# A change to a kernel

A Trainium2 kernel in raw Bass. Each change is traced through the code before it is run; then its result is given, and at the end why.

## The inputs

From the reference program:

~~~python
kernel_name = 'mk_conv_preact_d1_conv_nhwc192_6e5b9d'
_drawn_inputs = setup_inputs
def setup_inputs(seed: int = 0):
    np.random.seed(seed)
    _w = jnp.asarray
    def _rec_inputs():
        import jax
        import jax.numpy as jnp
        _gk = jax.random.key(seed)
        x = -4.65e-05 + 0.9999 * jax.random.normal(jax.random.fold_in(_gk, 1), (4, 256, 256, 192), jnp.float32)
        return x
    x = _rec_inputs()
    def _L0_conv_setup():
        import jax, jax.numpy as jnp
        import numpy as np
        WS = 8
        DR = 2
        HD = 32
        NHEAD = 6
        C = 192
        SHIFT = WS // 2
        DP = WS // DR
        NQ = WS * WS
        NK = DP * DP
        def _rel_index():
            coords = np.array([[i, j] for i in range(WS) for j in range(WS)])
            idx = coords[:, None, :] - coords[None, :, :] + WS - 1
            idx = idx[:, :WS * WS // DR // DR, :]
            return idx
        def _shift_mask(nh, nw):
            p, r, s = (WS, DR, WS - SHIFT)
            m = np.zeros((nh, nw, p, p, p // r, p // r), dtype=bool)
            m[-1, :, :s, :, s // r:, :] = True
            m[-1, :, s:, :, :s // r, :] = True
            m[:, -1, :, :s, :, s // r:] = True
            m[:, -1, :, s:, :, :s // r] = True
            return m.reshape(1, 1, nh * nw, p * p, (p // r) ** 2)
        key = jax.random.key(seed)
        ks = jax.random.split(key, 10)
        d = {}
        d['x'] = jax.random.normal(ks[0], (4, 256, 256, C), dtype=jnp.float32)
        sc = C ** (-0.5)
        d['Wq'] = jax.random.normal(ks[1], (C, C), dtype=jnp.float32) * sc
        d['bq'] = jax.random.normal(ks[2], (C,), dtype=jnp.float32) * 0.01
        d['Wk'] = jax.random.normal(ks[3], (C, C), dtype=jnp.float32) * sc
        d['bk'] = jax.random.normal(ks[4], (C,), dtype=jnp.float32) * 0.01
        d['Wv'] = jax.random.normal(ks[5], (C, C), dtype=jnp.float32) * sc
        d['bv'] = jax.random.normal(ks[6], (C,), dtype=jnp.float32) * 0.01
        d['Wo'] = jax.random.normal(ks[7], (C, C), dtype=jnp.float32) * sc
        d['bo'] = jax.random.normal(ks[8], (C,), dtype=jnp.float32) * 0.01
        d['rel_table'] = jax.random.normal(ks[9], (NHEAD, 2 * WS - 1, 2 * WS - 1), dtype=jnp.float32) * 0.02
        return d
    _L0_conv_all = _L0_conv_setup()
    _L0_conv_in = {k: v for k, v in _L0_conv_all.items() if k in ('Wq', 'bq', 'Wk', 'bk', 'Wv', 'bv', 'Wo', 'bo', 'rel_table', )}
    del _L0_conv_all
    return {
        "x": x,
        "L0_conv_Wq": _L0_conv_in["Wq"],
        "L0_conv_bq": _L0_conv_in["bq"],
        "L0_conv_Wk": _L0_conv_in["Wk"],
        "L0_conv_bk": _L0_conv_in["bk"],
        "L0_conv_Wv": _L0_conv_in["Wv"],
        "L0_conv_bv": _L0_conv_in["bv"],
        "L0_conv_Wo": _L0_conv_in["Wo"],
        "L0_conv_bo": _L0_conv_in["bo"],
        "L0_conv_rel_table": _L0_conv_in["rel_table"],
    }
def setup_inputs(seed=0):
    import zlib
    import numpy as np
    out = dict(_drawn_inputs(seed))
    spreads = {}
    factors = {'L0_conv_bq': 54.664,
     'L0_conv_bk': 64.0,
     'L0_conv_bv': 7.232,
     'L0_conv_bo': 7.412,
     'L0_conv_rel_table': 8.0}
    for name, (base, spread) in spreads.items():
        noise = np.random.default_rng([zlib.crc32(name.encode()), seed]).standard_normal(out[name].shape)
        drawn = base * np.exp(spread * noise) if base else spread * noise
        out[name] = jnp.asarray(drawn.astype(out[name].dtype))
    for name, factor in factors.items():
        out[name] = (out[name] * factor).astype(out[name].dtype)
    return out
~~~

## The kernel

This version passes the check below. Parts that the changes do not touch are left out, as marked.

~~~python
import numpy as np
import concourse.bass as bass
from concourse import mybir
from contextlib import ExitStack
F32 = mybir.dt.float32
F16 = mybir.dt.float16
ALU = mybir.AluOpType
ACT = mybir.ActivationFunctionType
AX = mybir.AxisListType
B, H, W, C = 4, 256, 256, 192
WS, SHIFT = 8, 4
HEADS, HD = 6, 32
NQ, NK = WS * WS, (WS // 2) ** 2
GROUPS, GC = 32, 6
EPS = 1e-5
ROWS = H // WS
WB = 8
BLOCKS = W // WS // WB
TOK = WB * NQ
CA, CB = 128, C - 128
HA, HB = CA // HD, CB // HD
KEYS = WB * NK
# ... lines 23 to 29 stand in the diff
            return ctx.enter_context(nc.sbuf_tensor(name, shape, dt))
        def sem(name):
            return ctx.enter_context(nc.semaphore(name))
        x_in = [sb(f"x_in{j}", [128, 4, C]) for j in range(BLOCKS)]
# ... lines 34 to 52 stand in the diff
        mask_left = sb("mask_left", [128, 128], F16)
        mask_left_last = sb("mask_left_last", [128, 128], F16)
        bias32 = sb("bias32", [128, HEADS, NK])
        bias16 = sb("bias16", [128, HEADS, NK], F16)
# ... lines 57 to 68 left out
        pick = sb("pick", [128, 2, GROUPS])
        picked = sb("picked", [128, 4, GROUPS])
        norm = sb("norm", [128, 4])
# ... lines 72 to 78 stand in the diff
        s_bias = sem("s_bias")
        s_x = [sem(f"s_x{j}") for j in range(BLOCKS)]
        s_o = [sem(f"s_o{j}") for j in range(BLOCKS)]
# ... lines 82 to 94 stand in the diff
            return 2 * (1 if j < BLOCKS - 1 else 2) * (4 if last_row else 1)
        def counted(j, b, rows, full=0):
            usual, last = dmas(j, False), dmas(j, True)
            return 16 * usual * (b * ROWS + rows) + 16 * (last - usual) * (b + full)
        def stat_source(b, i):
            return bass.AP(tensor=x.tensor, offset=(b * H * W + i * ST) * C, ap=[[H * W // 128 * C, 128], [1, ST * C]])
        def pieces(dram, tile, b, i, j, last_row):
# ... lines 102 to 109 left out
                                      tile[4 * cx + cy:4 * (cx + ncx) - 3 + (3 if step == 1 else cy):step,
                                           2 * dy:2 * dy + 2, :].rearrange("p a c -> p (a c)")))
            assert len(found) == dmas(j, last_row)
# ... lines 113 to 123 stand in the diff
                    sp.dma_start(near, far).then_inc(s_x[j], 16)
            def store(b, i, j, last_row):
                found = pieces(out, x_out[j], b, i, j, last_row)
                for far, near in found:
                    sp.dma_start(far, near).then_inc(s_o[j], 16)
            for k in range(2):
                sp.dma_start(stat_x[k][:].rearrange("p t c -> p (t c)"), stat_source(0, k)).then_inc(s_stat[k], 16)
            with sp.Fori(1, ROWS // 2) as i:
                for k in range(2):
                    sp.wait_ge(v_stat[k], i)
# ... lines 134 to 137 left out
            for half in range(2):
                for m in range(4):
                    for cx in range(4):
                        for n1 in range(2):
# ... lines 142 to 145 left out
                            sp.dma_start(bias32[p:p + 4, :, 8 * n1:8 * n1 + 8], far).then_inc(s_bias, 16)
            def rows(b, with_stats):
                if with_stats:
                    sp.wait_ge(v_stat[0], b * ROWS + ROWS // 2)
                    sp.dma_start(stat_x[0][:].rearrange("p t c -> p (t c)"), stat_source(b + 1, 0)).then_inc(s_stat[0], 16)
                with sp.Fori(0, ROWS - 2) as i:
                    for j in range(BLOCKS):
                        sp.wait_ge(v_added[j], 2 * (b * ROWS + i + 1))
                        store(b, i, j, False)
                        load(b, i + 1, j, False)
                    if with_stats:
                        sp.wait_ge(v_stat[0], b * ROWS + i + 1 + ROWS // 2)
# ... lines 158 to 160 left out
                for j in range(BLOCKS):
                    sp.wait_ge(v_added[j], 2 * (b * ROWS + i + 1))
                    store(b, i, j, False)
                    load(b, i + 1, j, True)
                if with_stats:
                    sp.wait_ge(v_stat[0], b * ROWS + i + 1 + ROWS // 2)
                    sp.dma_start(stat_x[0][:].rearrange("p t c -> p (t c)"),
                                 stat_source(b + 1, i + 1)).then_inc(s_stat[0], 16)
                for j in range(BLOCKS):
                    sp.wait_ge(v_added[j], 2 * (b * ROWS + ROWS))
# ... lines 171 to 176 left out
            for j in range(BLOCKS):
                sp.wait_ge(s_o[j], counted(j, B, 0))
        @block.gpsimd
        def _(pool):
            steps = [0]
            def done(ins):
                steps[0] += 1
                ins.then_inc(s_setup_p, 1)
                pool.wait_ge(s_setup_p, steps[0])
            def select(view, pattern, base, cm, op, fill):
                done(nc.gpsimd.affine_select(out=view, in_=view, compare_op=op, fill=fill, base=base,
                                             pattern=pattern, channel_multiplier=cm))
            done(nc.gpsimd.memset(ident[:], 0.0))
            select(ident[:], [[-1, 128]], 0, 1, ALU.not_equal, 1.0)
            done(nc.gpsimd.memset(head_mask[:], 1.0))
            select(head_mask[:], [[-HD, HEADS]], 0, 1, ALU.is_ge, 0.0)
            select(head_mask[:], [[HD, HEADS]], HD - 1, -1, ALU.is_ge, 0.0)
# ... lines 194 to 200 stand in the diff
                    v = v[:, 1:2, :]
                for off in (0, 64):
                    select(v, [[0, v.shape[1]], [-1, 64]], -off, 1, ALU.not_equal, fill)
# ... lines 204 to 215 stand in the diff
            def done(ins):
# ... lines 217 to 227 stand in the diff
                return last
            with dve.Fori(0, ROWS // 2) as i:
# ... lines 230 to 242 left out
            cm = col_mask[:].rearrange("p h (x z) -> p h x z", x=2)
            done(nc.vector.tensor_scalar(rm[:, :, 0], rm[:, :, 0], top[:, 2:3], None, ALU.add))
# ... lines 245 to 250 stand in the diff
                done(nc.vector.tensor_copy(high, source))
                done(nc.vector.tensor_tensor(low, source, high, ALU.subtract))
            nc.vector.tensor_copy(bias16[64:128], bias16_low[64:128]).then_inc(s_setup, 1)
            def normalisation(b):
                count = [0]
                def link(ins):
                    count[0] += 1
                    ins.then_inc(v_chain, 1)
                    dve.wait_ge(v_chain, 11 * b + count[0])
                dve.wait_ge(v_stat[1], ROWS // 2)
                dve.wait_ge(v_stat[0], ROWS // 2 + b * ROWS)
                nc.vector.memset(norm_b[:], 0.0)
                for g in range(GROUPS):
                    last = nc.vector.bn_aggr(part[:, g, :], stats[:, g].rearrange("p r s -> p (r s)"))
                last.then_inc(v_part, 1)
                dve.wait_ge(v_part, b + 1)
                dve.wait_ge(p_mean, b + 1)
# ... lines 268 to 270 left out
                nc.vector.tensor_tensor(group_tmp[:], group_tmp[:], part[:, :, 1], ALU.add).then_inc(v_dev, 1)
                dve.wait_ge(p_var, b + 1)
                nc.vector.tensor_tensor(spread[:], ps[:, BV + 1, GROUPS:2 * GROUPS], half_eps[:], ALU.add).then_inc(v_var, 1)
# ... lines 274 to 278 left out
                nc.vector.tensor_tensor(norm_b[:], norm[:, 0:2], norm[:, 2:4], ALU.mult).then_inc(v_norm, 1)
            def pool_keys(n, j, arrived):
                dve.wait_ge(s_x[j], arrived)
                dve.wait_ge(v_pool, n)
                nc.vector.tensor_tensor(pool_dx[:], x_in[j][:, 0:4:2, :], x_in[j][:, 1:4:2, :], ALU.max).then_inc(v_pool1, 1)
# ... lines 284 to 313 stand in the diff
                dve.wait_ge(v_sum, n + 1)
                dve.wait_ge(v_probs, n)
                nc.vector.reciprocal(inverse[:], total[:]).then_inc(v_inv, 1)
                dve.wait_ge(v_inv, n + 1)
                nc.vector.tensor_tensor(flat, flat, inverse[:, :, None].to_broadcast(wide), ALU.mult).then_inc(v_probs, 1)
            def add_input(n, j, stored):
# ... lines 320 to 350 stand in the diff
            with dve.Fori(0, B - 1) as b:
                image(b, True)
# ... lines 353 to 426 stand in the diff
            with act.Fori(0, B) as b:
                image(b)
        @block.tensor
# ... lines 430 to 465 stand in the diff
                if rho is not None:
                    flat = row_mask[:].rearrange("p v h n -> p (v h n)")
                    for g in range(PAIRS):
                        mm(o[:, g, :], mask_left[:], flat[:, bass.ds(rho * HK, HK)], False, False)
                if j == BLOCKS - 1:
# ... lines 471 to 514 stand in the diff
                    n = (b * ROWS + i) * BLOCKS + j
                    more = not (last_row and j == BLOCKS - 1)
# ... lines 517 to 533 stand in the diff
                            score(n + 1, 1, nj)
                        elif nj:
                            score(n + 1, None, nj)
                        else:
                            score(n + 1, (i + 2) // ROWS, nj)
                    project_out(n)
# ... lines 540 to 558 stand in the diff
_INS = ["x", "Wq", "bq", "Wk", "bk", "Wv", "bv", "Wo", "bo"]
def kernel(**inputs):
# ... lines 561 to 572 left out
~~~

## The check

Each version is built for the chip and then run in the instruction-level simulator with its race detector on. The run must end, and the outputs must be finite and agree with the reference within bounds. A version can fail by a data race, a semaphore race, a deadlock, NaN or inf, wrong values, a read of memory that it has not written, or a refusal by the build. The simulator fills memory that was never written with NaN and refuses most reads of bytes that still belong to an earlier tile. The race detector takes semaphore waits and drains, with what follows from them, as order. Queue order serves between TensorE's matmuls and transposes, except in the row-tile case below; on another engine it does not order a compute instruction's write after an earlier compute instruction's read, whatever the distance. It also counts as data races, when nothing orders them, two engines on one PSUM bank and 32-partition quadrant, reads included; two matmuls from different row tiles of one tiling mode into one bank and quadrant; and two Pool instructions in which different Q7 cores both read or both write the same 16 partitions, the cores being counted from each operand's start partition. A wait on an engine's compute instruction covers its earlier compute instructions. Most reads of SBUF or PSUM bytes last written under another tensor's name are refused, padding included.

## Change 1, to the kernel above

~~~diff
--- before.py
+++ after.py
@@ -23,7 +23,10 @@
 HK = HEADS * NK
 PAIRS = WB // 2
 ST = H * W // 128 // ROWS
-BIG = 16384.0
+UP = 16.0
+SCALE = HD ** -0.5
+BIG = 32768.0
+SELECT_DVE = (3, 7)
 def attention_kernel(nc, x, wq, bq, wk, bk, wv, bv, wo, bo, flipped_table, out):
     with ExitStack() as ctx:
         def sb(name, shape, dt=F32):
@@ -34,19 +37,31 @@
         x_out = [sb(f"x_out{j}", [128, 4, C]) for j in range(BLOCKS)]
         pool_dx = sb("pool_dx", [128, 2, C])
         pooled = sb("pooled", [128, C])
-        xn_a, xn_b = sb("xn_a", [CA, TOK]), sb("xn_b", [CB + 1, TOK])
-        xd_a, xd_b = sb("xd_a", [CA, KEYS]), sb("xd_b", [CB + 1, KEYS])
-        q_a, q_b = sb("q_a", [CA, TOK]), sb("q_b", [CB, TOK])
-        kbd_a, kbd_b = sb("kbd_a", [CA, WB, HA, NK]), sb("kbd_b", [CB, WB, HB, NK])
-        vbt_a, vbt_b = sb("vbt_a", [CA, WB, HEADS, NK]), sb("vbt_b", [CB, WB, HEADS, NK])
-        vbd = sb("vbd", [HK, WB, C])
+        z_a, z_b = sb("z_a", [CA, TOK]), sb("z_b", [CB, TOK])
+        zd_a, zd_b = sb("zd_a", [CA, KEYS]), sb("zd_b", [CB, KEYS])
+        xh_a, xl_a, xs_b = (sb(n, [128, TOK], F16) for n in ("xh_a", "xl_a", "xs_b"))
+        dh_a, dl_a, ds_b = (sb(n, [128, KEYS], F16) for n in ("dh_a", "dl_a", "ds_b"))
+        qh_a, ql_a, qs_b = (sb(n, [128, TOK], F16) for n in ("qh_a", "ql_a", "qs_b"))
+        ks_a, ks_b = (sb(n, [128, 2, KEYS], F16) for n in ("ks_a", "ks_b"))
+        kbd_a = sb("kbd_a", [128, 2, WB, HA, NK], F16)
+        kbd_b = sb("kbd_b", [128, 2, WB, HB, NK], F16)
+        v16 = sb("v16", [KEYS, 2, C], F16)
+        vbd = sb("vbd", [HK, WB, 2, C], F16)
         scores = sb("scores", [128, PAIRS, HEADS, NK])
         top = sb("top", [128, PAIRS * HEADS])
         total = sb("total", [128, PAIRS * HEADS])
         inverse = sb("inverse", [128, PAIRS * HEADS])
-        probs_t = sb("probs_t", [HK, TOK])
-        at_a, at_b = sb("at_a", [CA, TOK]), sb("at_b", [CB + 1, TOK])
-        weights = {n: (sb(f"w{n}_a", [CA, C]), sb(f"w{n}_b", [CB + 1, C])) for n in "qkvo"}
+        ph, pl = (sb(n, [HK, TOK], F16) for n in ("ph", "pl"))
+        ah_a, al_a, as_b = (sb(n, [128, TOK], F16) for n in ("ah_a", "al_a", "as_b"))
+        w16 = {n: sb(f"w16_{n}", [128, 4, C + (CB if n == "k" else 0)], F16) for n in "qkvo"}
+        w32_a, w32_b = sb("w32_a", [128, C]), sb("w32_b", [128, C])
+        qk_bias = sb("qk_bias", [128, 4])
+        row_bias32 = sb("row_bias32", [1, 2, C])
+        row_bias = sb("row_bias", [128, 2, C], F16)
+        ones_vectors = sb("ones_vectors", [128, 2, 128], F16)
+        mask_a = sb("mask_a", [128, HA, NK], F16)
+        mask_b = sb("mask_b", [128, HB, NK], F16)
+        spread_w = sb("spread_w", [128, WB, 2 * 80 + 48], F16)
         ident = sb("ident", [128, 128])
         head_mask = sb("head_mask", [128, HEADS])
         two_ident = sb("two_ident", [128, 128], F16)
@@ -72,7 +87,8 @@
         norm_b = sb("norm_b", [128, 2])
         ps = ctx.enter_context(nc.psum_tensor("ps", [128, 8, 512], F32))
         BX, BQ, BK, BS, BV = 0, 2, 4, 5, 6
-        s_const = sem("s_const")
+        s_weight, s_vector = sem("s_weight"), sem("s_vector")
+        s_split = sem("s_split")
         s_setup = sem("s_setup")
         s_setup_p = sem("s_setup_p")
         s_setup_v = sem("s_setup_v")
@@ -82,13 +98,15 @@
         s_stat = [sem(f"s_stat{k}") for k in range(2)]
         v_stat = [sem(f"v_stat{k}") for k in range(2)]
         v_added = [sem(f"v_added{j}") for j in range(BLOCKS)]
-        (p_xt, p_kx, p_q, p_kv, p_s, p_vt, p_pt, p_av, p_wo, p_mean, p_var) = [
-            sem(n) for n in "p_xt p_kx p_q p_kv p_s p_vt p_pt p_av p_wo p_mean p_var".split()]
-        (a_xn, a_xd, a_q, a_vt, a_exp, a_pt, a_av) = [
-            sem(n) for n in "a_xn a_xd a_q a_vt a_exp a_pt a_av".split()]
-        (v_pool1, v_pool, v_kv, v_vt, v_max, v_sub, v_sum, v_inv, v_probs, v_part, v_dev, v_var, v_norm,
-         v_chain) = [sem(n) for n in ("v_pool1 v_pool v_kv v_vt v_max v_sub v_sum v_inv v_probs v_part "
-                                      "v_dev v_var v_norm v_chain").split()]
+        (p_kx, p_xt, p_kv, p_qa, p_q, p_s, p_sel, p_pt, p_av, p_wo, p_mean, p_var) = [
+            sem(n) for n in "p_kx p_xt p_kv p_qa p_q p_s p_sel p_pt p_av p_wo p_mean p_var".split()]
+        (a_zd, a_z, a_kv, a_qa, a_qb, a_sel, a_exp, a_pt, a_ava, a_avb) = [
+            sem(n) for n in "a_zd a_z a_kv a_qa a_qb a_sel a_exp a_pt a_ava a_avb".split()]
+        (v_pool1, v_pool, v_dh, v_xh, v_ks, v_kbd, v_v, v_q, v_sel, v_max, v_sub, v_sum, v_inv, v_probs, v_pt,
+         v_av, v_part, v_dev, v_var, v_norm, v_chain) = [
+            sem(n) for n in ("v_pool1 v_pool v_dh v_xh v_ks v_kbd v_v v_q v_sel v_max v_sub v_sum v_inv v_probs "
+                             "v_pt v_av v_part v_dev v_var v_norm v_chain").split()]
+        g_dl, g_xl = sem("g_dl"), sem("g_xl")
         g_rstd = sem("g_rstd")
         block = ctx.enter_context(nc.Block())
         def dmas(j, last_row):
@@ -113,11 +131,19 @@
             return found
         @block.sync
         def _(sp):
-            for n, w, bb in (("q", wq, bq), ("k", wk, bk), ("v", wv, bv), ("o", wo, bo)):
-                wa, wb = weights[n]
-                sp.dma_start(wa[:], w[0:CA, :]).then_inc(s_const, 16)
-                sp.dma_start(wb[0:CB, :], w[CA:C, :]).then_inc(s_const, 16)
-                sp.dma_start(wb[CB:CB + 1, :], bb.rearrange("(a c) -> a c", a=1)).then_inc(s_const, 16)
+            for k, w in enumerate((wq, wk, wv, wo)):
+                if k:
+                    sp.wait_ge(s_split, k)
+                sp.dma_start(w32_a[:], w[0:CA, :]).then_inc(s_weight, 16)
+                for half in (0, CB):
+                    sp.dma_start(w32_b[half:half + CB, :], w[CA:C, :]).then_inc(s_weight, 16)
+            for k, w in enumerate((bq, bk)):
+                column = w.rearrange("(c a) -> c a", a=1)
+                sp.dma_start(qk_bias[:, 2 * k:2 * k + 1], column[0:CA]).then_inc(s_vector, 16)
+                for half in (0, CB):
+                    sp.dma_start(qk_bias[half:half + CB, 2 * k + 1:2 * k + 2], column[CA:C]).then_inc(s_vector, 16)
+            for k, w in enumerate((bv, bo)):
+                sp.dma_start(row_bias32[:, k, :], w.rearrange("(a c) -> a c", a=1)).then_inc(s_vector, 16)
             def load(b, i, j, last_row):
                 found = pieces(x, x_in[j], b, i, j, last_row)
                 for far, near in found:
@@ -194,7 +220,7 @@
             done(nc.gpsimd.memset(pick[:], 1.0))
             select(pick[:], [[CA, 2], [-GC, GROUPS]], 0, 1, ALU.is_ge, 0.0)
             select(pick[:], [[-CA, 2], [GC, GROUPS]], GC - 1, -1, ALU.is_ge, 0.0)
-            for t, fill in ((two_ident, 1.0), (mask_left, BIG), (mask_left_last, BIG)):
+            for t, fill in ((two_ident, UP * UP), (mask_left, BIG), (mask_left_last, BIG)):
                 done(nc.gpsimd.memset(t[:], 0.0))
                 v = t[:].rearrange("p (a q) -> p a q", a=2)
                 if t is mask_left_last:
@@ -204,12 +230,27 @@
             for t, kv, bit in ((row_mask[:, 1], "y", 1), (col_mask[:], "x", 0)):
                 done(nc.gpsimd.memset(t, 0.0))
             done(nc.gpsimd.memset(row_mask[:, 0], 0.0))
+            done(nc.gpsimd.memset(spread_w[:], 0.0))
+            select(spread_w[:, :, 80:96], [[-NK, WB], [-1, NK]], 0, 1, ALU.not_equal, 1.0)
+            done(nc.gpsimd.memset(ones_vectors[:], 0.0))
+            for k, one in enumerate((1.0, UP)):
+                for r in (0, 32):
+                    done(nc.gpsimd.memset(ones_vectors[r:r + 1, k, :], one))
             done(nc.gpsimd.memset(averager[:], 1.0 / 128))
             done(nc.gpsimd.memset(power[:], -0.5))
             nc.gpsimd.memset(half_eps[:], EPS).then_inc(s_setup, 1)
+            def low_parts(n):
+                pool.wait_ge(v_dh, n + 1)
+                nc.gpsimd.tensor_tensor(dl_a[:], zd_a[:], dh_a[:], ALU.subtract)
+                nc.gpsimd.tensor_tensor(ds_b[CB:128, :], zd_b[:], ds_b[0:CB, :], ALU.subtract).then_inc(g_dl, 1)
+                pool.wait_ge(v_xh, n + 1)
+                nc.gpsimd.tensor_tensor(xl_a[:], z_a[:], xh_a[:], ALU.subtract)
+                nc.gpsimd.tensor_tensor(xs_b[CB:128, :], z_b[:], xs_b[0:CB, :], ALU.subtract).then_inc(g_xl, 1)
             with pool.Fori(0, B) as b:
                 pool.wait_ge(v_var, b + 1)
                 nc.gpsimd.tensor_tensor(group_mv[:, 1, :], spread[:], power[:], ALU.pow).then_inc(g_rstd, 1)
+                with pool.Fori(0, ROWS * BLOCKS) as n:
+                    low_parts(b * (ROWS * BLOCKS) + n)
         @block.vector
         def _(dve):
             steps = [0]
@@ -217,11 +258,27 @@
                 steps[0] += 1
                 ins.then_inc(s_setup_v, 1)
                 dve.wait_ge(s_setup_v, steps[0])
-            done(nc.vector.memset(xn_b[CB:CB + 1, :], 1.0))
-            done(nc.vector.memset(xd_b[CB:CB + 1, :], 1.0))
-            done(nc.vector.memset(at_b[CB:CB + 1, :], 1.0))
-            done(nc.vector.memset(vbt_a[:], 0.0))
-            done(nc.vector.memset(vbt_b[:], 0.0))
+            for t in (*w16.values(), row_bias, ks_b):
+                done(nc.vector.memset(t[:], 0.0))
+            for k, n in enumerate("qkvo"):
+                t = w16[n]
+                dve.wait_ge(s_weight, 16 * 3 * (k + 1))
+                for w in (w32_a, w32_b):
+                    done(nc.vector.tensor_scalar(w[:], w[:], UP, None, ALU.mult))
+                rest = slice(0, CB) if n != "o" else slice(CB, 128)
+                for slot, w, rows in ((0, w32_a, slice(0, 128)), (2, w32_b, slice(0, 128))):
+                    done(nc.vector.tensor_copy(t[:, slot, 0:C], w[:]))
+                    rows = rows if slot == 0 else rest
+                    done(nc.vector.tensor_tensor(t[rows, slot + 1, 0:C], w[rows, :], t[rows, slot, 0:C], ALU.subtract))
+                if n == "k":
+                    done(nc.vector.tensor_copy(t[:, :, C:C + CB], t[:, :, CA:C]))
+                nc.vector.memset(top[:, 0:1], 0.0).then_inc(s_split, 1)
+                dve.wait_ge(s_split, k + 1)
+            dve.wait_ge(s_vector, 16 * 8)
+            done(nc.vector.tensor_scalar(qk_bias[:], qk_bias[:], UP, None, ALU.mult))
+            done(nc.vector.tensor_scalar(row_bias32[:], row_bias32[:], UP, None, ALU.mult))
+            done(nc.vector.tensor_copy(row_bias[0:1], row_bias32[:]))
+            done(nc.vector.tensor_tensor(row_bias[32:33], row_bias32[:], row_bias[0:1], ALU.subtract))
             def take_in(k, row, groups):
                 for g in groups:
                     last = nc.vector.bn_stats(stats[:, g, row, :], stat_x[k][:, :, GC * g:GC * g + GC])
@@ -245,6 +302,10 @@
             done(nc.vector.tensor_scalar(rm[:, :, 1], rm[:, :, 1], top[:, 4:5], None, ALU.add))
             done(nc.vector.tensor_scalar(cm[:, :, 0], cm[:, :, 0], top[:, 3:4], None, ALU.add))
             done(nc.vector.tensor_scalar(cm[:, :, 1], cm[:, :, 1], top[:, 5:6], None, ALU.add))
+            done(nc.vector.tensor_copy(mask_a[:], head_mask[:, 0:HA, None].to_broadcast([128, HA, NK])))
+            done(nc.vector.tensor_tensor(mask_b[:], head_mask[:, 0:HB, None].to_broadcast([128, HB, NK]),
+                                         head_mask[:, HB:2 * HB, None].to_broadcast([128, HB, NK]), ALU.add))
+            done(nc.vector.tensor_scalar(bias32[:], bias32[:], 1.0 / SCALE, None, ALU.mult))
             for h in range(HEADS):
                 source = bias32[:, h].rearrange("p (y x) -> p x y", x=4)
                 high, low = (t[:, h].rearrange("p (x y) -> p x y", x=4) for t in (bias16, bias16_low))
@@ -284,30 +345,71 @@
                 dve.wait_ge(v_pool1, n + 1)
                 dve.wait_ge(p_kx, n)
                 nc.vector.tensor_tensor(pooled[:], pool_dx[:, 0], pool_dx[:, 1], ALU.max).then_inc(v_pool, 1)
+            def high_parts(n):
+                dve.wait_ge(a_zd, n + 1)
+                dve.wait_ge(p_kv, n)
+                nc.vector.tensor_copy(dh_a[:], zd_a[:])
+                nc.vector.tensor_copy(ds_b[0:CB, :], zd_b[:]).then_inc(v_dh, 1)
+                dve.wait_ge(a_z, n + 1)
+                dve.wait_ge(p_q, n)
+                nc.vector.tensor_copy(xh_a[:], z_a[:])
+                nc.vector.tensor_copy(xs_b[0:CB, :], z_b[:]).then_inc(v_xh, 1)
             def keys_values(n):
-                dve.wait_ge(p_kv, n + 1)
+                dve.wait_ge(a_kv, n + 1)
+                dve.wait_ge(v_kbd, n)
+                nc.vector.scalar_tensor_tensor(ks_a[:, 1, :], ps[:, BK, 0:KEYS], qk_bias[:, 2:3], ks_a[:, 0, :],
+                                               ALU.add, ALU.subtract)
+                nc.vector.scalar_tensor_tensor(ks_b[0:CB, 1, :], ps[0:CB, BK, KEYS:2 * KEYS], qk_bias[0:CB, 3:4],
+                                               ks_b[0:CB, 0, :], ALU.add, ALU.subtract).then_inc(v_ks, 1)
+                nc.vector.tensor_tensor(v16[:, 1, :], ps[:, BK, 2 * KEYS:2 * KEYS + C], v16[:, 0, :],
+                                        ALU.subtract).then_inc(v_v, 1)
+                dve.wait_ge(v_ks, n + 1)
                 dve.wait_ge(p_s, n)
-                dve.wait_ge(p_vt, 4 * n)
-                for k, (t, rows, heads, h0) in enumerate(((kbd_a, CA, HA, 0), (kbd_b, CB, HB, 0),
-                                                          (vbt_a, CA, HA, 0), (vbt_b, CB, HB, HA))):
-                    source = ps[0:rows, BK, KEYS * k:KEYS * k + KEYS].rearrange("p (w n) -> p w n", n=NK)
+                for t, source, mask, heads in ((kbd_a, ks_a, mask_a, HA), (kbd_b, ks_b, mask_b, HB)):
+                    wide = [128, 2 * WB, heads, NK]
                     last = nc.vector.tensor_tensor(
-                        t[:, :, h0:h0 + heads, :],
-                        source[:, :, None, :].to_broadcast([rows, WB, heads, NK]),
-                        head_mask[0:rows, None, 0:heads, None].to_broadcast([rows, WB, heads, NK]), ALU.mult)
-                    if k == 1:
-                        last.then_inc(v_kv, 1)
-                last.then_inc(v_vt, 1)
-            def softmax(n):
-                flat = scores[:].rearrange("p g h n -> p (g h) n")
+                        t[:].rearrange("p s w h n -> p (s w) h n"),
+                        source[:].rearrange("p s (w n) -> p (s w) n", n=NK)[:, :, None, :].to_broadcast(wide),
+                        mask[:, None, :, :].to_broadcast(wide), ALU.mult)
+                last.then_inc(v_kbd, 1)
+            def queries(n):
+                dve.wait_ge(a_qa, n + 1)
+                nc.vector.scalar_tensor_tensor(ql_a[:], ps[:, BQ, :], qk_bias[:, 0:1], qh_a[:], ALU.add, ALU.subtract)
+                for half in range(2):
+                    cols = slice(TOK // 2 * half, TOK // 2 * (half + 1))
+                    dve.wait_ge(a_qb, 2 * n + half + 1)
+                    last = nc.vector.scalar_tensor_tensor(
+                        qs_b[CB:128, cols], ps[CB * half:CB * half + CB, BQ + 1, 0:TOK // 2],
+                        qk_bias[CB * half:CB * half + CB, 1:2], qs_b[0:CB, cols], ALU.add, ALU.subtract)
+                last.then_inc(v_q, 1)
+            def spread_values(n):
+                dve.wait_ge(p_av, n)
+                for w in SELECT_DVE:
+                    dve.wait_ge(p_sel, WB * n + w + 1)
+                    nc.vector.tensor_copy(vbd[:, w].rearrange("p s c -> p (s c)"),
+                                          ps[0:HK, BV + w % 2, 0:2 * C]).then_inc(v_sel, 1)
+            def probs_low(n):
+                dve.wait_ge(a_pt, n + 1)
+                dve.wait_ge(p_av, n)
+                nc.vector.tensor_tensor(pl[:], ps[0:HK, BS, :], ph[:], ALU.subtract).then_inc(v_pt, 1)
+            def attended_low(n):
+                dve.wait_ge(p_wo, n)
+                dve.wait_ge(a_ava, n + 1)
+                nc.vector.tensor_tensor(al_a[:], ps[:, BX, :], ah_a[:], ALU.subtract)
+                dve.wait_ge(a_avb, n + 1)
+                nc.vector.tensor_tensor(as_b[0:CB, :], ps[CB:128, BX + 1, :], as_b[CB:128, :],
+                                        ALU.subtract).then_inc(v_av, 1)
+            flat = scores[:].rearrange("p g h n -> p (g h) n")
+            wide = [128, PAIRS * HEADS, NK]
+            def softmax_head(n):
                 source = ps[:, BS, 0:PAIRS * HK].rearrange("p (a n) -> p a n", n=NK)
-                wide = [128, PAIRS * HEADS, NK]
                 dve.wait_ge(p_s, n + 1)
                 dve.wait_ge(v_sub, n)
                 nc.vector.tensor_reduce(top[:], source, AX.X, ALU.max).then_inc(v_max, 1)
                 dve.wait_ge(v_max, n + 1)
                 dve.wait_ge(p_pt, n)
                 nc.vector.tensor_tensor(flat, source, top[:, :, None].to_broadcast(wide), ALU.subtract).then_inc(v_sub, 1)
+            def softmax_tail(n):
                 dve.wait_ge(a_exp, n + 1)
                 dve.wait_ge(v_inv, n)
                 nc.vector.tensor_reduce(total[:], flat, AX.X, ALU.add).then_inc(v_sum, 1)
@@ -320,31 +422,45 @@
                 dve.wait_ge(p_wo, n + 1)
                 dve.wait_ge(s_o[j], stored)
                 for k in range(2):
-                    nc.vector.tensor_tensor(x_out[j][:, 2 * k:2 * k + 2, :],
-                                            ps[:, BQ + k, 0:2 * C].rearrange("p (m c) -> p m c", m=2),
-                                            x_in[j][:, 2 * k:2 * k + 2, :], ALU.add).then_inc(v_added[j], 1)
+                    nc.vector.scalar_tensor_tensor(x_out[j][:, 2 * k:2 * k + 2, :],
+                                                   ps[:, BQ + k, 0:2 * C].rearrange("p (m c) -> p m c", m=2),
+                                                   1.0 / (UP * UP), x_in[j][:, 2 * k:2 * k + 2, :],
+                                                   ALU.mult, ALU.add).then_inc(v_added[j], 1)
             def row(b, i, with_stats, last_row):
                 for j in range(BLOCKS):
                     n = (b * ROWS + i) * BLOCKS + j
-                    softmax(n)
-                    if not (last_row and j == BLOCKS - 1):
-                        keys_values(n + 1)
-                    add_input(n, j, counted(j, b, i))
+                    more = not (last_row and j == BLOCKS - 1)
+                    softmax_tail(n)
+                    if more:
+                        high_parts(n + 1)
+                    probs_low(n)
+                    spread_values(n)
                     if j < BLOCKS - 2:
                         pool_keys(n + 2, j + 2, counted(j + 2, b, i + 1, int(last_row)))
                     elif not last_row:
                         pool_keys(n + 2, j - 2, counted(j - 2, b, i + 2, (i + 2) // ROWS))
+                    if more:
+                        keys_values(n + 1)
+                        queries(n + 1)
+                    attended_low(n)
                     if with_stats:
                         if j == 0:
                             dve.wait_ge(s_stat[0], 16 * (ROWS // 2 + b * ROWS + i + 1))
                         last = take_in(0, i, range(8 * j, 8 * j + 8))
                         if j == BLOCKS - 1:
                             last.then_inc(v_stat[0], 1)
+                    if more:
+                        softmax_head(n + 1)
+                    add_input(n, j, counted(j, b, i))
             def image(b, with_stats):
                 normalisation(b)
                 for j in range(2):
                     pool_keys(b * ROWS * BLOCKS + j, j, counted(j, b, 1))
-                keys_values(b * ROWS * BLOCKS)
+                n = b * ROWS * BLOCKS
+                high_parts(n)
+                keys_values(n)
+                queries(n)
+                softmax_head(n)
                 with dve.Fori(0, ROWS - 1) as i:
                     row(b, i, with_stats, False)
                 row(b, ROWS - 1, with_stats, True)
@@ -353,74 +469,80 @@
             image(B - 1, False)
         @block.scalar
         def _(act):
-            def split(t, order):
-                if order == "cells":
-                    return t.rearrange("p (w m c) -> p m w c", w=WB, m=4)
-                return t.rearrange("p (m w c) -> p w m c", w=WB, m=4)
             def norm_x(n):
                 act.wait_ge(p_xt, n + 1)
-                act.wait_ge(p_q, n)
-                nc.scalar.activation(xn_a[:], ps[:, BX, :], ACT.Identity, bias=norm_b[:, 0:1], scale=norm[:, 0:1])
-                nc.scalar.activation(xn_b[0:CB, :], ps[0:CB, BX + 1, :], ACT.Identity,
-                                     bias=norm_b[0:CB, 1:2], scale=norm[0:CB, 1:2]).then_inc(a_xn, 1)
+                act.wait_ge(v_xh, n)
+                act.wait_ge(g_xl, n)
+                nc.scalar.activation(z_a[:], ps[:, BX, :], ACT.Identity, bias=norm_b[:, 0:1], scale=norm[:, 0:1])
+                nc.scalar.activation(z_b[:], ps[0:CB, BX + 1, :], ACT.Identity,
+                                     bias=norm_b[0:CB, 1:2], scale=norm[0:CB, 1:2]).then_inc(a_z, 1)
             def norm_keys(n):
                 act.wait_ge(p_kx, n + 1)
-                act.wait_ge(p_kv, n)
-                nc.scalar.activation(xd_a[:],
-                                     ps[:, BK, 0:KEYS], ACT.Identity,
-                                     bias=norm_b[:, 0:1], scale=norm[:, 0:1])
-                nc.scalar.activation(xd_b[0:CB, :],
-                                     ps[0:CB, BK, KEYS:2 * KEYS],
-                                     ACT.Identity, bias=norm_b[0:CB, 1:2], scale=norm[0:CB, 1:2]).then_inc(a_xd, 1)
+                act.wait_ge(v_dh, n)
+                act.wait_ge(g_dl, n)
+                nc.scalar.activation(zd_a[:], ps[:, BK, 0:KEYS], ACT.Identity, bias=norm_b[:, 0:1], scale=norm[:, 0:1])
+                nc.scalar.activation(zd_b[:], ps[0:CB, BK, KEYS:2 * KEYS], ACT.Identity,
+                                     bias=norm_b[0:CB, 1:2], scale=norm[0:CB, 1:2]).then_inc(a_zd, 1)
+            def keys_values(n):
+                act.wait_ge(p_kv, n + 1)
+                act.wait_ge(v_kbd, n)
+                act.wait_ge(p_sel, WB * n)
+                nc.scalar.activation(ks_a[:, 0, :], ps[:, BK, 0:KEYS], ACT.Identity, bias=qk_bias[:, 2:3])
+                nc.scalar.activation(ks_b[:, 0, :], ps[:, BK, KEYS:2 * KEYS], ACT.Identity, bias=qk_bias[:, 3:4])
+                nc.scalar.activation(v16[:, 0, :], ps[:, BK, 2 * KEYS:2 * KEYS + C], ACT.Copy).then_inc(a_kv, 1)
             def queries(n):
+                act.wait_ge(p_qa, n + 1)
+                act.wait_ge(p_s, n)
+                nc.scalar.activation(qh_a[:], ps[:, BQ, :], ACT.Identity, bias=qk_bias[:, 0:1]).then_inc(a_qa, 1)
                 act.wait_ge(p_q, n + 1)
-                act.wait_ge(p_s, n)
-                nc.scalar.activation(split(q_a[:], "cells"), ps[:, BQ, :].rearrange("p (m w c) -> p m w c", w=WB, m=4),
-                                     ACT.Copy, scale=HD ** -0.5)
-                nc.scalar.activation(split(q_b[:], "cells"),
-                                     ps[0:CB, BQ + 1, :].rearrange("p (m w c) -> p m w c", w=WB, m=4),
-                                     ACT.Copy, scale=HD ** -0.5).then_inc(a_q, 1)
+                for half in range(2):
+                    nc.scalar.activation(qs_b[0:CB, TOK // 2 * half:TOK // 2 * (half + 1)],
+                                         ps[CB * half:CB * half + CB, BQ + 1, 0:TOK // 2],
+                                         ACT.Identity, bias=qk_bias[CB * half:CB * half + CB, 1:2]).then_inc(a_qb, 1)
             def values(n):
                 act.wait_ge(p_av, n)
-                for k in range(4):
-                    act.wait_ge(p_vt, 4 * n + k + 1)
-                    nc.scalar.activation(vbd[:, 2 * k:2 * k + 2, :].rearrange("p w c -> p (w c)"),
-                                         ps[0:HK, BV + k % 2, 0:2 * C], ACT.Copy).then_inc(a_vt, 1)
+                for w in range(WB):
+                    if w not in SELECT_DVE:
+                        act.wait_ge(p_sel, WB * n + w + 1)
+                        nc.scalar.activation(vbd[:, w].rearrange("p s c -> p (s c)"),
+                                             ps[0:HK, BV + w % 2, 0:2 * C], ACT.Copy).then_inc(a_sel, 1)
             def exps(n):
                 act.wait_ge(v_sub, n + 1)
                 nc.scalar.activation(scores[:].rearrange("p g h n -> p (g h n)"),
-                                     scores[:].rearrange("p g h n -> p (g h n)"), ACT.Exp).then_inc(a_exp, 1)
+                                     scores[:].rearrange("p g h n -> p (g h n)"), ACT.Exp,
+                                     scale=SCALE / (UP * UP)).then_inc(a_exp, 1)
             def probs(n):
                 act.wait_ge(p_pt, n + 1)
                 act.wait_ge(p_av, n)
-                nc.scalar.activation(probs_t[:], ps[0:HK, BV, :], ACT.Copy).then_inc(a_pt, 1)
+                nc.scalar.activation(ph[:], ps[0:HK, BS, :], ACT.Copy).then_inc(a_pt, 1)
             def attended(n):
                 act.wait_ge(p_av, n + 1)
                 act.wait_ge(p_wo, n)
-                nc.scalar.activation(split(at_a[:], "windows"), ps[:, BX, :].rearrange("p (w m c) -> p w m c", w=WB, m=4),
-                                     ACT.Copy)
-                nc.scalar.activation(split(at_b[0:CB, :], "windows"),
-                                     ps[0:CB, BX + 1, :].rearrange("p (w m c) -> p w m c", w=WB, m=4),
-                                     ACT.Copy).then_inc(a_av, 1)
+                nc.scalar.activation(ah_a[:], ps[:, BX, :], ACT.Copy).then_inc(a_ava, 1)
+                nc.scalar.activation(as_b[CB:128, :], ps[CB:128, BX + 1, :], ACT.Copy).then_inc(a_avb, 1)
             def row(b, i, last_row):
                 for j in range(BLOCKS):
                     n = (b * ROWS + i) * BLOCKS + j
                     more = not (last_row and j == BLOCKS - 1)
-                    exps(n)
-                    values(n)
                     if more:
                         norm_keys(n + 1)
                         norm_x(n + 1)
                     probs(n)
-                    if more:
+                    values(n)
+                    if more:
+                        keys_values(n + 1)
                         queries(n + 1)
                     attended(n)
+                    if more:
+                        exps(n + 1)
             def image(b):
                 n = b * ROWS * BLOCKS
                 act.wait_ge(v_norm, b + 1)
                 norm_keys(n)
                 norm_x(n)
+                keys_values(n)
                 queries(n)
+                exps(n)
                 with act.Fori(0, ROWS - 1) as i:
                     row(b, i, False)
                 row(b, ROWS - 1, True)
@@ -430,36 +552,47 @@
         def _(pe):
             def mm(o, left, right, start, stop):
                 return nc.tensor.matmul(o, left, right, start=start, stop=stop, skip_group_check=True)
+            def tokens(t, w):
+                return t.rearrange("p (m w c) -> p m w c", w=WB, c=NK)[:, :, w, :]
             def transposes(n, j, arrived):
                 pe.wait_ge(s_x[j], arrived)
                 pe.wait_ge(v_pool, n + 1)
-                pe.wait_ge(v_vt, n)
+                pe.wait_ge(v_v, n)
                 nc.tensor.transpose(ps[0:CA, BK, 0:KEYS], pooled[:, 0:CA], ident[:])
                 nc.tensor.transpose(ps[0:CB, BK, KEYS:2 * KEYS], pooled[:, CA:C], ident[:]).then_inc(p_kx, 1)
                 for m in range(4):
-                    nc.tensor.transpose(ps[0:CA, BX, 128 * m:128 * m + 128], x_in[j][:, m, 0:CA], ident[:])
-                    last = nc.tensor.transpose(ps[0:CB, BX + 1, 128 * m:128 * m + 128], x_in[j][:, m, CA:C], ident[:])
+                    columns = [ps[0:rows, BX + k, :].rearrange("p (w m c) -> p w m c", w=WB, c=NK)[:, :, m, :]
+                               for k, rows in enumerate((CA, CB))]
+                    nc.tensor.transpose(columns[0], x_in[j][:, m, 0:CA], ident[:])
+                    last = nc.tensor.transpose(columns[1], x_in[j][:, m, CA:C], ident[:])
                 last.then_inc(p_xt, 1)
-            def project(n):
-                pe.wait_ge(a_xd, n + 1)
-                for k, w in enumerate("kv"):
-                    wa, wb = weights[w]
-                    for chunk, (lo, hi) in enumerate(((0, CA), (CA, C))):
-                        o = ps[0:hi - lo, BK, (2 * k + chunk) * KEYS:(2 * k + chunk + 1) * KEYS]
-                        mm(o, wa[:, lo:hi], xd_a[:], True, False)
-                        last = mm(o, wb[:, lo:hi], xd_b[:], False, True)
-                last.then_inc(p_kv, 1)
-                pe.wait_ge(a_xn, n + 1)
-                wa, wb = weights["q"]
-                for chunk, (lo, hi) in enumerate(((0, CA), (CA, C))):
-                    o = ps[0:hi - lo, BQ + chunk, :]
-                    mm(o, wa[:, lo:hi], xn_a[:], True, False)
-                    last = mm(o, wb[:, lo:hi], xn_b[:], False, True)
+            def products(o, pairs):
+                for k, (left, right) in enumerate(pairs):
+                    last = mm(o, left, right, k == 0, k == len(pairs) - 1)
+                return last
+            def project_keys(n):
+                pe.wait_ge(v_dh, n + 1)
+                pe.wait_ge(g_dl, n + 1)
+                operand = [(0, dh_a), (1, dh_a), (0, dl_a), (2, ds_b), (3, ds_b)]
+                for lo in (0, CA):
+                    products(ps[:, BK, lo:lo + KEYS], [(w16["k"][:, s, lo:lo + 128], t[:]) for s, t in operand])
+                products(ps[:, BK, 2 * KEYS:2 * KEYS + C], [(ones_vectors[:, 0, :], row_bias[:, 0, :])] +
+                         [(t[:], w16["v"][:, s, :]) for s, t in operand]).then_inc(p_kv, 1)
+            def project_queries(n):
+                pe.wait_ge(v_xh, n + 1)
+                pe.wait_ge(g_xl, n + 1)
+                operand = [(0, xh_a), (1, xh_a), (2, xs_b), (3, xs_b), (0, xl_a)]
+                products(ps[:, BQ, :], [(w16["q"][:, s, 0:CA], t[:]) for s, t in operand]).then_inc(p_qa, 1)
+                for k, (s, t) in enumerate(operand):
+                    for half in range(2):
+                        last = mm(ps[CB * half:CB * half + CB, BQ + 1, 0:TOK // 2], w16["q"][:, s, CA:C],
+                                  t[:, TOK // 2 * half:TOK // 2 * (half + 1)], k == 0, k == len(operand) - 1)
                 last.then_inc(p_q, 1)
             def score(n, rho, j):
                 pe.wait_ge(v_sub, n)
-                pe.wait_ge(a_q, n + 1)
-                pe.wait_ge(v_kv, n + 1)
+                pe.wait_ge(v_pt, n)
+                pe.wait_ge(v_q, n + 1)
+                pe.wait_ge(v_kbd, n + 1)
                 o = ps[:, BS, 0:PAIRS * HK].rearrange("p (g k) -> p g k", g=PAIRS)
                 mm(o, two_ident[:], bias16[:].rearrange("p h n -> p (h n)")[:, None, :].to_broadcast([128, PAIRS, HK]),
                    True, False)
@@ -471,44 +604,58 @@
                     mm(o[:, PAIRS - 1, :], mask_left_last[:], col_mask[:].rearrange("p h n -> p (h n)"), False, False)
                 for w in range(WB):
                     p = 64 * (w % 2)
-                    mm(o[p:p + 64, w // 2, 0:HA * NK], q_a[:, NQ * w:NQ * w + NQ],
-                       kbd_a[:, w].rearrange("p h n -> p (h n)"), False, False)
-                    last = mm(o[p:p + 64, w // 2, HA * NK:HK], q_b[:, NQ * w:NQ * w + NQ],
-                              kbd_b[:, w].rearrange("p h n -> p (h n)"), False, w >= WB - 2)
+                    cols = slice(NQ * w, NQ * w + NQ)
+                    k_high, k_low = (kbd_a[:, s, w].rearrange("p h n -> p (h n)") for s in range(2))
+                    for left, right in ((qh_a, k_high), (qh_a, k_low), (ql_a, k_high)):
+                        mm(o[p:p + 64, w // 2, 0:HA * NK], left[:, cols], right, False, False)
+                    for s in range(2):
+                        last = mm(o[p:p + 64, w // 2, HA * NK:HK], qs_b[:, cols],
+                                  kbd_b[:, s, w].rearrange("p h n -> p (h n)"), False, s == 1 and w >= WB - 2)
                 last.then_inc(p_s, 1)
+            def selected(n, w):
+                if w in SELECT_DVE:
+                    pe.wait_ge(v_sel, len(SELECT_DVE) * n + SELECT_DVE.index(w) + 1)
+                else:
+                    mine = [k for k in range(WB) if k not in SELECT_DVE]
+                    pe.wait_ge(a_sel, len(mine) * n + mine.index(w) + 1)
             def values(n):
-                pe.wait_ge(v_vt, n + 1)
-                pe.wait_ge(a_pt, n)
-                for k in range(4):
-                    pe.wait_ge(a_vt, 4 * n + k - 1) if k else pe.wait_ge(a_vt, 4 * n)
-                    for w in (0, 1):
-                        nc.tensor.transpose(ps[0:HK, BV + k % 2, C * w:C * w + CA],
-                                            vbt_a[:, 2 * k + w].rearrange("p h n -> p (h n)"), ident[:])
-                        last = nc.tensor.transpose(ps[0:HK, BV + k % 2, C * w + CA:C * w + C],
-                                                   vbt_b[:, 2 * k + w].rearrange("p h n -> p (h n)"), ident[0:CB, 0:CB])
-                    last.then_inc(p_vt, 1)
+                pe.wait_ge(v_v, n + 1)
+                for w in range(WB):
+                    if w < 2:
+                        pe.wait_ge(a_sel, (WB - len(SELECT_DVE)) * n)
+                        pe.wait_ge(v_sel, len(SELECT_DVE) * n)
+                    else:
+                        selected(n, w - 2)
+                    o = ps[:, BV + w % 2, 0:2 * C].rearrange("p (s c) -> p s c", s=2)
+                    for h in range(HEADS):
+                        at = 80 - NK * h
+                        last = mm(o[:, :, HD * h:HD * h + HD], spread_w[:, w, at:at + 128],
+                                  v16[:, :, HD * h:HD * h + HD], True, True)
+                    last.then_inc(p_sel, 1)
             def probs(n):
                 pe.wait_ge(v_probs, n + 1)
-                pe.wait_ge(a_vt, 4 * n + 3)
                 for g in range(PAIRS):
-                    last = nc.tensor.transpose(ps[0:HK, BV, 128 * g:128 * g + 128],
+                    last = nc.tensor.transpose(ps[0:HK, BS, 128 * g:128 * g + 128],
                                                scores[:, g].rearrange("p h n -> p (h n)"), ident[:])
                 last.then_inc(p_pt, 1)
             def attend(n):
-                pe.wait_ge(a_pt, n + 1)
-                pe.wait_ge(a_vt, 4 * n + 4)
+                pe.wait_ge(v_pt, n + 1)
+                selected(n, WB - 2)
+                selected(n, WB - 1)
                 for w in range(WB):
-                    mm(ps[0:CA, BX, NQ * w:NQ * w + NQ], vbd[:, w, 0:CA], probs_t[:, NQ * w:NQ * w + NQ], True, True)
-                    last = mm(ps[0:CB, BX + 1, NQ * w:NQ * w + NQ], vbd[:, w, CA:C],
-                              probs_t[:, NQ * w:NQ * w + NQ], True, True)
+                    cols = slice(NQ * w, NQ * w + NQ)
+                    for bank, c in ((BX, 0), (BX + 1, C - 128)):
+                        last = products(tokens(ps[:, bank, :], w), [(vbd[:, w, s, c:c + 128], t[:, cols])
+                                                            for s, t in ((0, ph), (0, pl), (1, ph))])
                 last.then_inc(p_av, 1)
             def project_out(n):
-                pe.wait_ge(a_av, n + 1)
-                wa, wb = weights["o"]
+                pe.wait_ge(v_av, n + 1)
                 for m in range(4):
-                    o = ps[:, BQ + m // 2, C * (m % 2):C * (m % 2) + C]
-                    mm(o, at_a[:, 128 * m:128 * m + 128], wa[:], True, False)
-                    last = mm(o, at_b[:, 128 * m:128 * m + 128], wb[:], False, True)
+                    cols = slice(128 * m, 128 * m + 128)
+                    last = products(ps[:, BQ + m // 2, C * (m % 2):C * (m % 2) + C],
+                                    [(ones_vectors[:, 1, :], row_bias[:, 1, :])] +
+                                    [(t[:, cols], w16["o"][:, s, :])
+                                     for s, t in ((0, ah_a), (1, ah_a), (0, al_a), (2, as_b), (3, as_b))])
                 last.then_inc(p_wo, 1)
             def row(b, i, last_row):
                 for j in range(BLOCKS):
@@ -517,17 +664,19 @@
                     nj = (j + 1) % BLOCKS
                     arrived = (counted(nj, b, i + 1, int(last_row)) if nj else
                                counted(nj, b, i + 2, (i + 2) // ROWS))
-                    values(n)
-                    if more:
-                        pe.wait_ge(a_av, n)
+                    if more:
+                        pe.wait_ge(v_av, n)
                         transposes(n + 1, nj, arrived)
                     probs(n)
-                    if more:
+                    values(n)
+                    if more:
+                        project_keys(n + 1)
                         if j:
                             pe.wait_ge(v_added[j - 1], 2 * (b * ROWS + i + 1))
                         else:
                             pe.wait_ge(v_added[BLOCKS - 1], 2 * (b * ROWS + i))
-                        project(n + 1)
+                        project_queries(n + 1)
+                        pe.wait_ge(a_z, n + 2)
                     attend(n)
                     if more:
                         if last_row:
@@ -540,19 +689,19 @@
             def image(b):
                 n = b * ROWS * BLOCKS
                 pe.wait_ge(v_part, b + 1)
-                pe.wait_ge(a_vt, 4 * n)
+                pe.wait_ge(v_sel, len(SELECT_DVE) * n)
                 mm(ps[:, BV + 1, 0:GROUPS], averager[:], part[:, :, 0], True, True).then_inc(p_mean, 1)
                 pe.wait_ge(v_dev, b + 1)
                 mm(ps[:, BV + 1, GROUPS:2 * GROUPS], averager[:], group_tmp[:], True, True).then_inc(p_var, 1)
-                pe.wait_ge(a_av, n)
+                pe.wait_ge(v_av, n)
                 pe.wait_ge(v_added[BLOCKS - 1], 2 * b * ROWS)
                 transposes(n, 0, counted(0, b, 1))
-                project(n)
+                project_keys(n)
+                project_queries(n)
                 score(n, None, 0)
                 with pe.Fori(0, ROWS - 1) as i:
                     row(b, i, False)
                 row(b, ROWS - 1, True)
-            pe.wait_ge(s_const, 16 * 12)
             pe.wait_ge(s_setup, 2)
             with pe.Fori(0, B) as b:
                 image(b)
~~~

### Trace

1. The hunks in order.
- Constants: `UP = 16.0`, `SCALE`, `BIG = 32768.0`, `SELECT_DVE = (3, 7)`.
- Buffers: fp32 operands become fp16 high/low pairs (`xh_a`, `xl_a`, `xs_b`, `dh_a`, `dl_a`, `ds_b`, `ks_*`, `v16`, `ph`, `pl`, `ah_a`, `w16`). New: `w32_a/b`, `qk_bias`, `row_bias32` [1,2,192], `row_bias` [128,2,192], `ones_vectors`, `mask_a/b`, `spread_w`.
- Semaphores: `s_const` becomes `s_weight`, `s_vector`, `s_split`; new `p_qa`, `p_sel`, `a_kv`, `a_sel`, `v_dh`, `v_xh`, `g_dl`, `g_xl` and others.
- Sync: weights staged through `w32_*`, biases into `qk_bias` and `row_bias32`.
- Pool: fills, `spread_w`, `ones_vectors`, new `low_parts`.
- Vector setup: weight split, bias split, masks.
- Vector loop: `high_parts`, `keys_values`, `queries`, `spread_values`, `probs_low`, `attended_low`, split softmax.
- Scalar: copies now write the high halves; `ph` is read from bank BS.
- Tensor: multi-term products, `values` as selection matmuls into BV and BV+1, `probs` into BS; the `s_const` wait is removed.

2. SBUF space, per partition: `x_in` and `x_out` 2 × 4 × 3072 = 24,576; `w16` 1536 × 3 + 2048 = 6,656; `vbd` 6,144; `spread_w` 8 × 208 × 2 = 3,328; nine [128,512] fp16 tiles plus `ph`, `pl` 11,264. The removed `vbt_*` and fp32 weights were of like size. The statistics tiles are left out, so no total can be formed; growth is small.

3. Weight staging counts. Each weight issues 3 DMAs on `s_weight`, and Vector waits `16 * 3 * (k + 1)`: 48, 96, 144, 192. Can weight k+1 fill weight k's count? `sp.wait_ge(s_split, k)` holds the next three DMAs until Vector has incremented `s_split`, which it does after `done` waits on all reads of `w32_*`. The bias DMAs number 2 × 3 + 2 = 8, matching `16 * 8`. With `s_const` gone, Tensor's `pe.wait_ge(s_setup, 2)` follows the Vector increment issued after the `done` chain, so `w16` and `row_bias` are ordered before first use.

4. Operand legality in the weight split. For q, k, v, slot 2 uses `t[0:64, 3]`, `w[0:64]`, `t[0:64, 2]`: both inputs start at partition 0. For o, `rest = slice(CB, 128)`, so both inputs start at 64. Both forms have equal input starts.

5. The bias split. `tensor_tensor(row_bias[32:33], row_bias32[:], row_bias[0:1], ALU.subtract)` reads two SBUF inputs at partition 0 and writes partition 32. The Trainium skill, VectorE: DVE Perf Modes, says the back end compares the start partitions of SBUF inputs, pointer scalar included, and refuses a difference; an output starting in another quadrant than the last output only makes the instruction held. The inputs agree, and the `done` waits order it. Partitions other than 0 and 32 were zeroed by the `memset` over `row_bias`, so the K=128 product with `ones_vectors` reads written bytes.

6. The same test on the loop instructions. In `queries`, half 0: PSUM input at 0, scalar `qk_bias[0:64, 1:2]` at 0, `qs_b[0:CB, cols]` at 0. Half 1: `ps[64:128, BQ + 1, 0:256]`, scalar `qk_bias[CB * half:CB * half + CB, 1:2]` = `qk_bias[64:128, 1:2]`, second tensor `qs_b[0:CB, cols]`. Is the pointer scalar in SBUF? `qk_bias = sb("qk_bias", [128, 4])`, so yes. The two SBUF inputs start at 64 and 0. The page cited in step 5 lists `scalar_tensor_tensor` among the checked instructions, counts the pointer scalar, names NCC_IBIR297, and exempts only a scalar that lies in PSUM. This instruction falls under the refusal, and it is emitted in `image` and in every `row`.

7. The other partition-shifted instructions. `attended_low` reads `ps[CB:128, BX + 1, :]` and `as_b[CB:128, :]`: one SBUF input. `keys_values` reads `qk_bias[0:CB, 3:4]` and `ks_b[0:CB, 0, :]`, both at 0. The Scalar half 1 is an activation, which that list does not name; its input and bias both start at 64. Pool's `tensor_tensor(ds_b[CB:128, :], zd_b[:], ds_b[0:CB, :])` has both inputs at 0. Half 1 of `queries` stands alone.

8. Pool neighbours in `low_parts`. The first instruction reads `zd_a`, `dh_a` and writes `dl_a` on 128 partitions. The second, with no wait between, reads `zd_b`, `ds_b[0:64]` with cores 0 to 3 and writes `ds_b[64:128]`, which counted from its start is also cores 0 to 3. Do different cores write the same 16 partitions? In the first, partitions 64 to 79 belong to core 4; in the second, to core 0. If the rule goes by partitions alone and not by bytes, this is a data race at n = 0. The second and third instructions are separated only by `pool.wait_ge(v_xh, n + 1)`, which does not follow from `g_dl`, so the same question arises there. The tensors differ, so this is likely rather than certain, and it would be met only at run time.

9. Bank BK. `project_keys(n)` writes columns 0:128, 128:256 and 256:448, each group complete before the next `start`. Scalar reads after `p_kv`; Vector reads after `a_kv`, which sits on Scalar's last read; the next transposes wait `v_v`, on Vector's last BK read. `project_keys` overwrites BK after `v_dh`, which follows `a_zd`. The bank is passed hand to hand.

10. Banks BQ and BQ+1. Vector reads BQ after `a_qa` while Tensor may write BQ+1, a different bank. Vector half 0 reads quadrants 0 and 1 of BQ+1 after `a_qb` = 2n+1, while Scalar half 1 reads quadrants 2 and 3. `project_out(n)` follows `score(n + 1)` and its `v_q` wait. In the last block there is no `score(n + 1)`, and `v_av` at n+1 follows the earlier Vector reads.

11. Selection counts, n = 0. `p_sel` runs 1 to 8. Scalar handles w = 0,1,2,4,5,6, giving `a_sel` 1 to 6; Vector handles 3 and 7. For w = 5, `selected(0, 3)` waits `v_sel` ≥ 1; for w = 6, `selected(0, 4)` waits `a_sel` ≥ 4; `attend` waits `a_sel` ≥ 6 and `v_sel` ≥ 2. At n = 511, the last block, these are 6 × 511 + 6 = 3072 and 1024, the totals. Is there a cycle with Vector's order `probs_low`, then `spread_values`? Tensor issues `probs(n)` before `values(n)` and Scalar does likewise, so `a_pt` arrives first.

12. Bank BS now also holds the transposed probabilities. `probs(n)` waits `v_probs`, after `v_sub`; Vector reads after `a_pt`; `score(n + 1)` waits `v_pt` ≥ n+1. Scaling: q and k each carry 16, the bias carries 256 / SCALE, and the exp uses `SCALE / (UP * UP)`; the output carries 16 × 16, removed in `add_input`. The mask values are built in lines left out.

13. Weighing. The mismatch of step 6, scalar at partition 64 against tensor at partition 0 in one `scalar_tensor_tensor`, is independent of schedule and comes at the build, before any simulation. The Pool pair of step 8 ranks second, as a possible data race if the build lets step 6 through. Counts and banks close elsewhere. The forecast is a refusal by the build.

Verdict before the run: the build refuses it (chance of passing: 10 in 100).

### Result

The version failed with a data race.

~~~text
RaceCondition: Serialization hazard (Pool instruction with Q7 core 4 writing SBUF partitions 64-79 then Pool instruction with Q7 core 0 writing SBUF partitions 64-79): the earlier instruction is Pool instruction #38 and engine Pool is only synchronized with Pool instructions through #37 when the current instruction issues; two Q7 cores both reading, or both writing, the same 16 SBUF partitions at the same time can corrupt data and hang the Pool engine (seen on trn2 hardware). Make the Pool engine wait for the earlier instruction's completion before it issues the current one.
Earlier instruction:
I-1273 :  PL TensorTensor wait:S[v_dh]>=R[Pool_tmp_1270] out=[dt.float16@dl_a_set:[[128, 128], [1, 128]]] in=[dt.float32@zd_a_set:[[128, 128], [1, 128]], dt.float16@dh_a_set:[[128, 128], [1, 128]]] op=AluOpType.subtract 
Current instruction:
I-1274 :  PL TensorTensor out=[dt.float16@ds_b_set+8192:[[128, 64], [1, 128]]] in=[dt.float32@zd_b_set:[[128, 64], [1, 128]], dt.float16@ds_b_set:[[128, 64], [1, 128]]] op=AluOpType.subtract  update:S[g_dl]++1
~~~

## Trying a fix

Step 8 found this: `dl_a` is #38, whose core 4 writes partitions 64-79; the current instruction writes them through core 0 of `ds_b[CB:128, :]`, while Pool is synchronized only through #37. The `xl_a`, `xs_b` and next-iteration neighbours repeat the slip. Each needs a wait on completion.

~~~diff
--- before.py
+++ after.py
@@ -107,5 +107,5 @@
             sem(n) for n in ("v_pool1 v_pool v_dh v_xh v_ks v_kbd v_v v_q v_sel v_max v_sub v_sum v_inv v_probs "
                              "v_pt v_av v_part v_dev v_var v_norm v_chain").split()]
-        g_dl, g_xl = sem("g_dl"), sem("g_xl")
+        g_dl, g_xl, g_low = sem("g_dl"), sem("g_xl"), sem("g_low")
         g_rstd = sem("g_rstd")
         block = ctx.enter_context(nc.Block())
@@ -242,9 +242,13 @@
             def low_parts(n):
                 pool.wait_ge(v_dh, n + 1)
-                nc.gpsimd.tensor_tensor(dl_a[:], zd_a[:], dh_a[:], ALU.subtract)
+                nc.gpsimd.tensor_tensor(dl_a[:], zd_a[:], dh_a[:], ALU.subtract).then_inc(g_low, 1)
+                pool.wait_ge(g_low, 2 * n + 1)
                 nc.gpsimd.tensor_tensor(ds_b[CB:128, :], zd_b[:], ds_b[0:CB, :], ALU.subtract).then_inc(g_dl, 1)
+                pool.wait_ge(g_dl, n + 1)
                 pool.wait_ge(v_xh, n + 1)
-                nc.gpsimd.tensor_tensor(xl_a[:], z_a[:], xh_a[:], ALU.subtract)
+                nc.gpsimd.tensor_tensor(xl_a[:], z_a[:], xh_a[:], ALU.subtract).then_inc(g_low, 1)
+                pool.wait_ge(g_low, 2 * n + 2)
                 nc.gpsimd.tensor_tensor(xs_b[CB:128, :], z_b[:], xs_b[0:CB, :], ALU.subtract).then_inc(g_xl, 1)
+                pool.wait_ge(g_xl, n + 1)
             with pool.Fori(0, B) as b:
                 pool.wait_ge(v_var, b + 1)
~~~

Every Pool instruction of `low_parts` is now waited for before the next issues, across iterations too. `g_low` gains two per block, so 2n+1 and 2n+2 are exact and end at 1024; `g_dl` and `g_xl` keep their counts. The waits need only issued Pool work, so they add no cycle. The run got past the build, so the operand starts of step 6 look harmless here. A hidden race or value fault in this large rewrite remains the main risk. Chance of passing: 82 in 100.

The patched version passed the check.

The pass confirms that ordering the Pool writes removes the race and that no second fault shows in the check; the patched version was not run on a chip. Each of the first three waits added to `low_parts` gives up the overlap of two neighbours. "next-iteration neighbours repeat the slip" is false: the next `v_dh` already follows `project_queries(n)`, which waited on `g_xl`. So `pool.wait_ge(g_xl, n + 1)` adds no order. The run tested no hunk alone.

## Why change 1 failed

The deciding rule comes from the check's description and the message: two Pool instructions in which different cores write the same 16 partitions need an ordering wait or an explicit drain, the cores being counted from each operand's start, even where the tensors differ. Before the change, Pool's printed setup writes, apart from the last, were followed by the wait in `done`, and the loop held no `low_parts`.

The message says the overlap can corrupt data and hang Pool on trn2. The Trainium skill, GPSIMD Engine Reference, confirms that consecutive Pool instructions do not synchronise the cores.

The trace in hindsight. Step 6 went wrong: "This instruction falls under the refusal". It assumed that the back end's comparison of SBUF input starts would fire in this build for half 1 of `queries`, whose first tensor lies in PSUM. The build accepted it, and the patched version has the same instruction. The page's wording does cover it; why no refusal came is not shown, and the pass settles nothing about the chip. Step 13 then ranked this above the race and forecast a refusal that did not come.

Step 8 had the cause but hedged: "The tensors differ, so this is likely rather than certain". The check's printed rule speaks of the same 16 partitions and never of bytes or tensors, and no wait stands between the two lines, so it was certain at n = 0. The counts of steps 2, 3 and 11 recount correctly.

To carry over. When a change adds Pool instructions whose operands start at different partitions, work out which core touches each group of 16 partitions. Where different cores both read or both write one group, require a wait that orders the later instruction after the earlier one's completion, directly or through other engines, or an explicit Pool drain between them, even when the tensors differ.
